# A change to a kernel

A Trainium2 kernel in raw Bass. Each change is traced through the code before it is run; then its result is given, and at the end why.

## The inputs

From the reference program:

~~~python
kernel_name = 'mk_conv_seq_d2_conv_nchw96_r4_490bd8'
~~~

The reference program's inputs, by name, type and shape:

~~~text
x: float32 [4, 24, 64, 64]
L0_conv_rpb_table: float32 [225, 3]
L0_conv_qkv_w: float32 [72, 24]
L0_conv_qkv_b: float32 [72]
L0_conv_proj_w: float32 [24, 24]
L0_conv_proj_b: float32 [24]
L0_conv_norm1_g: float32 [24]
L0_conv_norm1_b: float32 [24]
L0_conv_norm2_g: float32 [24]
L0_conv_norm2_b: float32 [24]
L0_conv_pin_w: float32 [126, 24]
L0_conv_dw_w: float32 [126, 1, 3, 3]
L0_conv_pout_w: float32 [24, 63]
L1_conv_w1: float32 [24, 24]
L1_conv_b1: float32 [24]
L1_conv_g1: float32 [24]
L1_conv_be1: float32 [24]
L1_conv_m1: float32 [24]
L1_conv_v1: float32 [24]
L1_conv_wg: float32 [48, 48]
L1_conv_bg: float32 [48]
L1_conv_gg: float32 [48]
L1_conv_beg: float32 [48]
L1_conv_mg: float32 [48]
L1_conv_vg: float32 [48]
L1_conv_w2: float32 [24, 48]
L1_conv_b2: float32 [24]
L1_conv_g2: float32 [24]
L1_conv_be2: float32 [24]
L1_conv_m2: float32 [24]
L1_conv_v2: float32 [24]
L1_conv_wf1: float32 [96, 24]
L1_conv_bf1: float32 [96]
L1_conv_wf2: float32 [24, 96]
L1_conv_bf2: float32 [24]
~~~

## The kernel

This version passes the check below. Parts that the changes do not touch are left out, as marked.

~~~python
from contextlib import ExitStack
import concourse.bass as bass
from concourse import mybir
F32 = mybir.dt.float32
F32R = mybir.dt.float32r
ALU = mybir.AluOpType
ACT = mybir.ActivationFunctionType
AX = mybir.AxisListType
B, C, H, W = 4, 24, 64, 64
NT = H * W
WS, SHIFT = 8, 4
NH, HD = 3, 8
HID = 63
BC = B * C
G2 = 2 * C
F4 = 4 * C
CH = 512
NCH = NT // CH
WT = WS * WS
NREG = 4
KX = BC + 1 + NREG
TOK = CH // 128
GR = TOK * B
TAP_RUNS = (((0, 0, 3), (3, 3, 2)), ((0, 6, 3), (3, 5, 1)))
TA, TB = 5, 4
MASKED = -100.0
LN_EPS, BN_EPS = 1e-5, 1e-5
PACK = {
# ... lines 29 to 40 left out
PACK_W = _at
PACK_LOADS = (0, PACK_AT["rpb"], PACK_AT["wproj"], PACK_W)
(V_N1G, V_N1B, V_B1, V_G1, V_BE1, V_M1, V_V1, V_B2, V_G2, V_BE2, V_M2, V_V2, V_BF2, V_BNEPS) = range(14)
PAD = 128
PLANES4, PLANES5 = (((m + 1) * WS - SHIFT) * W * C // NT for m in (4, 5))
PLACES = (((0, 0), (0, 1)), ((0, 2), (1, 2)), ((1, 1), (1, 0)))
VW = 2 * 2 * HD + 2
def build(nc, xw, xt, feat, pack, out):
    scratch = nc.dram_tensor("scratch", [B, PAD + C * NT + PAD], F32, kind="Internal").ap()
    with ExitStack() as ctx:
        def sb(stack, name, shape, dt=F32):
            return stack.enter_context(nc.sbuf_tensor(name, shape, dt))
        def sem(name):
            return ctx.enter_context(nc.semaphore(name))
        psum = ctx.enter_context(nc.psum_tensor("psum", [128, 8 * 512], F32))
        def bank(n, cols=512):
            return psum[:, 512 * n:512 * n + cols]
        pk = sb(ctx, "pk", [128, PACK_W])
        x1 = sb(ctx, "x1", [BC, H, W])
        small = sb(ctx, "small", [128, 16])
        wca = sb(ctx, "wca", [C * TA, 128])
        wcb = sb(ctx, "wcb", [C * TB, 128])
        sta = sb(ctx, "sta", [C * TA, 2, NT])
        stb = sb(ctx, "stb", [C * TB, 2, NT])
        def wt(name, c0=0, c1=None):
            r, c = PACK[name]
            a = PACK_AT[name]
            return pk[0:r, a + c0:a + (c if c1 is None else c1)]
        def vec(n):
            return wt("vecs", n, n + 1)
        wf1r = sb(ctx, "wf1r", [BC, 2, B * F4], F32R)
        stacked = [sta[0:BC, 0, :], stb[0:BC, 0, :]]
        att = ExitStack()
        xin = sb(att, "xin", [KX, NT])
        xtok = sb(att, "xtok", [128, NCH, GR * C])
        biasr = sb(att, "biasr", [128, 2, 2, NH * WT], F32R)
        posr = sb(att, "posr", [128, 128], F32R)
        cen = sb(att, "cen", [128, 2, GR, C])
        cen2 = sb(att, "cen2", [128, 2, GR, C])
# ... lines 80 to 89 left out
        stq = sb(att, "stq", [128, 2, 2, WS, 128])
# ... lines 91 to 100 left out
        late = ExitStack()
# ... lines 102 to 108 left out
        xj = sb(late, "xj", [BC, 2, CH])
        gg = sb(late, "gg", [BC, 2, 2, CH])
        x3 = sb(late, "x3", [BC, 2, CH])
        x3r = sb(late, "x3r", [BC, 2, 2, CH], F32R)
        gf = sb(late, "gf", [128, 2, 3, CH])
        yo = sb(late, "yo", [BC, 2, CH])
        late.close()
        first_x_in, x_in, channels_in, rows_in = (sem(n) for n in ("first_x_in", "x_in", "channels_in", "rows_in"))
        first_in, bias_in, weights_in = sem("first_in"), sem("bias_in"), sem("weights_in")
        zeroed = sem("zeroed")
        bias_high, bias_ready = sem("bias_high"), sem("bias_ready")
        roots_ready, folding, folded = sem("roots_ready"), sem("folding"), sem("folded")
        shift_made, shift_ready = sem("shift_made"), sem("shift_ready")
        sum_ready, cen_ready, sqr_ready, ssq_ready, var_ready, rstd_ready, xhat_ready, xs_turned, xs_ready = (
# ... lines 123 to 132 left out
        y_stored = [sem(f"y_stored{par}") for par in range(2)]
# ... lines 134 to 137 left out
        rz_ready, ot_ready, out_turned, mt_ready, projected, x1s_ready, x1_ready = (
            sem(n) for n in ("rz_ready", "ot_ready", "out_turned", "mt_ready", "projected", "x1s_ready", "x1_ready"))
        bordered = sem("bordered")
        pads_in, stack_in, edged = sem("pads_in"), [sem(f"stack_in{j}") for j in range(2)], sem("edged")
        conv_made, gelu_ready, gated_ready = sem("conv_made"), sem("gelu_ready"), sem("gated_ready")
        pout_made, x2_ready, w1_made, h_ready = sem("pout_made"), sem("x2_ready"), sem("w1_made"), sem("h_ready")
        h_doubled = sem("h_doubled")
        wf1_high, x3_sum, x3_high = sem("wf1_high"), sem("x3_sum"), sem("x3_high")
        hpart_ready, hmin_ready = sem("hpart_ready"), sem("hmin_ready")
        near_ready, xj_ready, wg_made, gg_ready = (
            sem(n) for n in ("near_ready", "xj_ready", "wg_made", "gg_ready"))
        w2_made, x3_ready, wf1_made, gf_ready, wf2_made, yo_ready = (
            sem(n) for n in ("w2_made", "x3_ready", "wf1_made", "gf_ready", "wf2_made", "yo_ready"))
        xj_in = [sem(f"xj_in{par}") for par in range(2)]
        stored = [sem(f"stored{par}") for par in range(2)]
        S1, T1, S2, T2, SG, TG, BF = 0, 1, 2, 3, 4, 5, 6
        R1, R2, RG, ROOT = 9, 10, 11, 12
        def col(n, rows=BC):
            return small[0:rows, n:n + 1]
        def wait(eng, s, count):
            if isinstance(count, int) and count <= 0:
                return
            eng.wait_ge(s, count)
        def chunk(buf, n):
            return buf[:, bass.ts(n, CH)]
        def keys_of(i, par):
            base = kmv[:, par, 0, i, :]
            dst = bass.AP(base.tensor, base.offset, [
                base.ap[0], [2 * NH * WT, WS // 2], [NH * WT + (NH - 1 - 2 * i) * WT, 2], [1, WT]])
            return dst, bank(7).rearrange("p (w e t) -> p w e t", e=2, t=WT)
        def gain_of(m):
            if isinstance(m, int) and m == NCH - 1:
                return xhat[:, :, :].rearrange("p k (b c) -> p (k b) c", c=C)
            return gained[:, :, :]
        def shift_of(par):
            shift = wt("shift2").unsqueeze(1).unsqueeze(1).to_broadcast([128, TOK, B, C])
            return (ytok[:, par].rearrange("p b (k c) -> p k b c", c=C),
                    cen2[:, par].rearrange("p (k b) c -> p k b c", b=B), shift)
        RUNS = tuple((stack, k, t, n) for stack, runs in zip((sta, stb), TAP_RUNS) for k, t, n in runs)
        def y_count(m):
            return 16 * (m // 2 + 2)
        def load_copies(queue, b, runs, c0, c1):
            for stack, k, t, n in runs:
                src = scratch[b]
                off = PAD + (t // 3 - 1) * W + t % 3 - 1 + c0 * NT
                src = bass.AP(src.tensor, src.offset + off, [[NT, c1 - c0], [1, n], [1, NT]])
                queue.dma_start(stack[C * k + n * c0:C * k + n * c1, b % 2, :], src).then_inc(stack_in[b % 2], 16)
        def stack_count(b):
            return 16 * len(RUNS) * (b // 2 + 1 + 2 * (b % 2 == 0))
        block = ctx.enter_context(nc.Block())
        @block.sync
        def _(sp):
            tokens = xtok[:, :, :].rearrange("p m n -> p (m n)")
            two = 2 * GR * C
            p0, p1, p2, p3 = PACK_LOADS
            sp.dma_start(tokens[:, 0:two], xt[:, 0:two]).then_inc(first_x_in, 16)
            sp.dma_start(pk[:, p0:p1], pack[:, p0:p1]).then_inc(first_in, 16)
            sp.dma_start(xin[BC:KX, :], feat).then_inc(rows_in, 16)
            sp.dma_start(pk[:, p1:p2], pack[:, p1:p2]).then_inc(bias_in, 16)
            sp.dma_start(tokens[:, two:], xt[:, two:]).then_inc(x_in, 16)
            sp.dma_start(pk[:, p2:p3], pack[:, p2:p3]).then_inc(weights_in, 16)
            sp.dma_start(xin[0:BC, :], xw).then_inc(channels_in, 16)
            sp.dma_start(bass.AP(scratch.tensor, 0, [[2 * PAD + C * NT, B], [PAD + C * NT, 2], [1, PAD]]),
                         feat[0:1, 0:2 * B * PAD].rearrange("o (b e n) -> (o b) e n", b=B, e=2))\
                .then_inc(pads_in, 16)
            def store_y(m, par):
                if isinstance(m, int) and m == NCH - 1:
                    sp.wait_ge(last_y, 1)
                else:
                    sp.wait_ge(y_ready, m + 1)
                at = (8 * m - SHIFT) * W
                parts = [(slice(0, 128), at, y_stored[par])]
                if isinstance(m, int) and m == 0:
                    parts = [(slice(0, 64), NT + at, wrap_stored), (slice(64, 128), 0, y_stored[par])]
                for own, token, done in parts:
                    if done is not wrap_stored and len(parts) > 1:
                        sp.wait_ge(wrap_stored, 16)
                    count = TOK * (own.stop - own.start)
                    dst = scratch[:, PAD:PAD + C * NT].rearrange("b (t c) -> b t c", c=C)[:, bass.ds(token, count), :]
# ... lines 217 to 223 left out
            for m in (4, 5):
                sp.wait_ge(y_stored[m % 2], y_count(m))
            load_copies(sp, 0, RUNS, PLANES4, PLANES5)
            store_y(6, 0)
            store_y(7, 1)
            for m in (6, 7):
                sp.wait_ge(y_stored[m % 2], y_count(m))
            load_copies(sp, 0, RUNS[:2], PLANES5, C)
            for b in range(1, B):
                if b >= 2:
                    sp.wait_ge(conv_made, NCH * (b - 1))
                load_copies(sp, b, RUNS, 0, C)
            out_rows = out.rearrange("b c h w -> (b c) (h w)")
            def place_xj(c):
                sp.wait_ge(xj_ready, c + 1)
                for p in range(2):
                    own, other = slice(G2 * p, G2 * p + G2), slice(G2 * (1 - p), G2 * (1 - p) + G2)
                    sp.dma_start(chunk(stacked[p], c)[other], xj[own, c % 2, :]).then_inc(xj_in[c % 2], 16)
            place_xj(1)
            for c in range(NCH):
                if c + 2 < NCH:
                    place_xj(c + 2)
                sp.wait_ge(yo_ready, c + 1)
                sp.dma_start(out_rows[:, c * CH:(c + 1) * CH], yo[:, c % 2, :]).then_inc(stored[c % 2], 16)
            for par in range(2):
                sp.wait_ge(stored[par], 16 * NCH // 2)
        @block.gpsimd
        def _(pool):
            g = nc.gpsimd
            g.memset(stq[:], 0.0)
            g.memset(power[:], -0.5).then_inc(y_stored[0], 16)
            g.memset(mt[:], 1.0).then_inc(y_stored[1], 16)
            g.memset(val[:], 0.0).then_inc(zeroed, 1)
            pool.wait_ge(zeroed, 1)
            blocks = val[:, :, :, :, :, :].rearrange("k a t p n c -> k (a t p n) c")
            for x in range(2):
                l = g.memset(blocks[64 * x:64 * x + 64, :, 2 * 2 * HD + x:2 * 2 * HD + x + 1], 1.0)
            l.then_inc(zeroed, 1)
            pool.wait_ge(zeroed, 2)
            def root(k, n, varied, done):
                pool.wait_ge(varied, n)
                g.tensor_tensor(rstd[:, k, :], var[:, k, :], power[:, :], ALU.pow).then_inc(done, 1)
            def with_gain(m, par):
                pool.wait_ge(cen2_ready, m + 1)
                g.tensor_tensor(gained[:, :, :], cen2[:, par],
                                wt("gain2").unsqueeze(1).to_broadcast([128, GR, C]), ALU.mult)\
                    .then_inc(gained_ready, 1)
            def second_norm(i, par):
                m = 2 * i + par
                with_gain(m, par)
                if not (isinstance(m, int) and m >= 6):
                    root(1, m + 1, var2_ready, rstd2_ready)
                pool.wait_ge(norm2_ready, m + 1)
                pool.wait_ge(y_stored[par], 16 * (i + 1))
                g.tensor_tensor(*shift_of(par), ALU.add).then_inc(y_ready, 1)
            def keep_x1(m, par):
                pool.wait_ge(x1s_ready, m + 1)
                r0 = 8 * m - SHIFT
                if isinstance(m, int) and m == 0:
                    g.tensor_copy(x1[:, H - SHIFT:H, :], x1s[:, par, 0:SHIFT])
                    g.tensor_copy(x1[:, 0:8 - SHIFT, :], x1s[:, par, SHIFT:8]).then_inc(x1_ready, 1)
                else:
                    g.tensor_copy(x1[:, bass.ds(r0, 8), :], x1s[:, par]).then_inc(x1_ready, 1)
            pool.wait_ge(weights_in, 16)
            def step(i, par, first=True, before=True, second=True):
                m = 2 * i + par
                if first:
                    root(0, m + 3, var_ready, rstd_ready)
                if second:
                    second_norm(i - 1, par)
                if before:
                    keep_x1(m - 1, 1 - par)
# ... lines 296 to 303 left out
            keep_x1(7, 1)
            def sub_near(i, par):
                c = 2 * i + par
                pool.wait_ge(near_ready, 2 * (c + 1))
                if isinstance(c, int) and c == 2:
                    pool.wait_ge(wg_made, 2)
                else:
                    wait(pool, xj_in[par], 32 * (i - 1 + par))
                g.tensor_tensor(xj[:, par, :], chunk(stacked[0], c), near[:, par].rearrange("p r w -> p (r w)"),
                                ALU.subtract).then_inc(xj_ready, 1)
            sub_near(0, 1)
            sub_near(1, 0)
            sub_near(1, 1)
            with pool.Fori(2, 4) as i:
                for par in range(2):
                    sub_near(i, par)
        @block.tensor
        def _(pe):
            mm = nc.tensor.matmul
            def make_qk(m, par):
                pe.wait_ge(xs_ready, m + 1)
                wait(pe, rows_ready, m + 1)
                wait(pe, x1s_ready, m - 2)
                mm(bank(6), wt("wq"), xs[:, par, :], start=True, stop=True).then_inc(q_made, 1)
                mm(bank(7), wt("wk"), xs[:, par, :], start=True, stop=True).then_inc(k_made, 1)
            def make_v(m, par):
                for odd, (free, made) in enumerate(((stq_ready, v0_made), (kmv_ready, v1_made))):
                    pe.wait_ge(free, m + 1)
                    for w in range(WS // 2):
                        t0 = (2 * w + odd) * WT
                        l = mm(bank(6 + odd)[0:WT, BC * w:BC * w + BC], xs[:, par, t0:t0 + WT], wt("wv"),
                               start=True, stop=True)
                    l.then_inc(made, 1)
            def turn_xhat(m):
                pe.wait_ge(xhat_ready, m + 1)
                for k in range(TOK):
                    l = nc.tensor.transpose(bank(7)[0:BC, 128 * k:128 * k + 128], xhat[:, k, :], wt("eye"))
                l.then_inc(xs_turned, 1)
            def turn_x1(m, par):
                pe.wait_ge(x1s_ready, m + 1)
                rows = x1s[:, par].rearrange("b r w -> b (r w)").rearrange("b (p k) -> b k p", k=TOK)
                for k in range(TOK):
                    l = nc.tensor.transpose(bank(7)[:, BC * k:BC * k + BC], rows[:, k, :],
                                            wt("eye", 0, BC)[0:BC])
                l.then_inc(x1_turned, 1)
# ... lines 349 to 361 left out
            def turn(t, w0):
                pe.wait_ge(diff_ready, 2 * (t + 1))
                wait(pe, probs_ready, t)
                for p in range(2):
                    for k in range(3):
                        at = 384 * p + 128 * k
                        l = nc.tensor.transpose(psum[:, 1024 + at:1024 + at + 128],
                                                diff[:, (w0 // 2) % 2, p, 128 * k:128 * k + 128], wt("eye"))
                l.then_inc(turned, 1)
# ... lines 371 to 384 left out
            def turn_out(m, par):
                pe.wait_ge(ot_ready, 2 * m + 2)
                flat = ot[:, par].rearrange("k a n c -> k (a n c)")
                for k in range(4):
                    l = nc.tensor.transpose(bank(6)[0:BC, 128 * k:128 * k + 128], flat[:, BC * k:BC * k + BC],
                                            wt("eye"))
                l.then_inc(out_turned, 1)
            def project(m):
                pe.wait_ge(mt_ready, m + 1)
                src = mt[:, :].rearrange("k (t j q) -> k j t q", j=2, q=WT)
                dst = bank(6)[0:BC].rearrange("k (t e q) -> k e t q", e=2, q=WT)
                for e in range(2):
                    for j in range(2):
                        at = BC * (2 * e + j)
                        l = mm(dst[:, e], wt("wproj", at, at + BC), src[:, j], start=(j == 0), stop=(j == 1))
                l.then_inc(projected, 1)
            def attend(m, par, coming=True, after=True, before=True, second=True):
                for l in range(4):
                    t = 4 * m + l
                    if after or l < 3:
                        turn(t + 1, (2 * l + 2) % WS)
                    if after or l < 2:
                        for e in range(2):
                            if l < 2:
                                scores(m, 2 * l + 4 + e, par)
                            else:
                                scores(m + 1, 2 * l - 4 + e, 1 - par)
                    if l == 0 and after:
                        make_qk(m + 1, 1 - par)
                    if l == 1 and after:
                        make_v(m + 1, 1 - par)
                    if l == 2:
                        pe.wait_ge(val_ready, m + 2 if after else m + 1)
                        if before:
                            turn_out(m - 1, 1 - par)
                        if second:
                            turn_x1(m - 2, par)
                    if l == 3:
                        if before:
                            project(m - 1)
                        if coming:
                            if second:
                                pe.wait_ge(cen2_ready, m - 1)
                            turn_xhat(m + 2)
                    mix(m, l, par)
# ... lines 430 to 459 left out
            def gated_out(n):
                pe.wait_ge(gated_ready, (B - 1) * NCH + n + 1)
                wait(pe, x2_ready, n - 1)
                for p in range(2):
                    l = mm(bank(4 + n % 2)[0:BC], wt("pout", BC * p, BC * p + BC), chunk(gated[:, p, :], n),
                           start=(p == 0), stop=(p == 1))
                l.then_inc(pout_made, 1)
            def first_product(n):
                pe.wait_ge(x2_ready, n + 1)
                wait(pe, h_doubled, n - 1)
                mm(bank(6 + n % 2)[0:BC], wt("w1"), chunk(x2, n), start=True, stop=True).then_inc(w1_made, 1)
            for b in range(B):
                pe.wait_ge(edged, b + 1)
# ... lines 473 to 485 left out
            def grapher_in_first():
                for p in range(2):
                    mm(bank(p)[0:BC], wt("wgh", BC * p, BC * p + BC), chunk(stacked[0], 0), start=True, stop=False)
                pe.wait_ge(xj_ready, 1)
                for p in range(2):
                    mm(bank(p)[0:BC], wt("wgx", BC * p, BC * p + BC), xj[:, 0, :], start=False, stop=True)\
                        .then_inc(wg_made, 1)
            def grapher_in(i, par):
                pe.wait_ge(xj_in[par], 32 * (i + par))
                wait(pe, gg_ready, 2 * (2 * i + par))
                for p in range(2):
                    mm(bank(p)[0:BC], wt("wg", BC * p, BC * p + BC), chunk(stacked[p], 2 * i + par),
                       start=True, stop=True).then_inc(wg_made, 1)
            def grapher_out(c, par):
                wait(pe, x3_ready, c)
                for p in range(2):
                    pe.wait_ge(gg_ready, 2 * c + p + 1)
                    l = mm(bank(2)[0:BC], wt("w2", BC * p, BC * p + BC), gg[:, par, p, :],
                           start=(p == 0), stop=(p == 1))
                l.then_inc(w2_made, 1)
            def mlp_in(c, par):
                pe.wait_ge(x3_ready, c + 1)
                wait(pe, gf_ready, 3 * c)
                for f in range(3):
                    for n, (part, x_part) in enumerate(((0, 0), (1, 0), (0, 1))):
                        l = mm(bank(3 + f), wf1r[:, part, 128 * f:128 * f + 128], x3r[:, par, x_part, :],
                               start=(n == 0), stop=(n == 2))
                    l.then_inc(wf1_made, 1)
            def mlp_out(c, par):
                wait(pe, yo_ready, c)
                for f in range(3):
                    pe.wait_ge(gf_ready, 3 * c + f + 1)
                    l = mm(bank(6)[0:BC], wt("wf2", BC * f, BC * f + BC), gf[:, par, f, :],
                           start=(f == 0), stop=(f == 2))
                l.then_inc(wf2_made, 1)
            for f in range(3):
                l = mm(bank(3)[:, f:f + 1], wt("wf1", 128 * f, 128 * f + 128), col(T2), start=True, stop=True)
            l.then_inc(shift_made, 1)
            grapher_in_first()
            pe.wait_ge(h_doubled, NCH)
            grapher_out(0, 0)
            grapher_in(0, 1)
            mlp_in(0, 0)
            with pe.Fori(0, 3) as i:
                for u in range(2):
                    c = 2 * i + 1 + u
                    par = (1 + u) % 2
                    grapher_out(c, par)
                    mlp_out(c - 1, 1 - par)
                    grapher_in(i + 1, u)
                    mlp_in(c, par)
            grapher_out(7, 1)
            mlp_out(6, 0)
            mlp_in(7, 1)
            mlp_out(7, 1)
        @block.scalar
        def _(act):
            a = nc.scalar.activation
            def square(k, m, par, centred, done):
                act.wait_ge(centred, m + 1)
                if k == 0:
                    wait(act, ssq_ready, m)
                a(sqr[:, k], (cen2 if k else cen)[:, par], ACT.Square).then_inc(done, 1)
            def take_xs(m, par):
                act.wait_ge(xs_turned, m + 1)
                wait(act, v1_made, m - 1)
                a(xs[0:BC, par, :], bank(7)[0:BC], ACT.Identity, bias=vec(V_N1B), scale=vec(V_N1G))\
                    .then_inc(xs_ready, 1)
# ... lines 554 to 569 left out
            def take_v(m, par):
                wait(act, mixed, 4 * (m - 1))
                act.wait_ge(v0_made, m + 1)
                act.wait_ge(v1_made, m + 1)
                for k, halves in enumerate(PLACES):
                    for x, (odd, i) in enumerate(halves):
                        v = bank(6 + odd)[0:WT, 0:4 * BC].rearrange("k (x j c) -> k x j c", j=2, c=C)
                        dst = val[64 * x:64 * x + 64, par, :, :, k, 0:4 * HD]\
                            .rearrange("k t p (j c) -> k (t p) j c", j=2)[:, :, :, HD * x:HD * x + HD]
                        l = a(dst, v[:, :, :, HD * i:HD * i + HD], ACT.Copy)
                l.then_inc(val_ready, 1)
            def take_out(m):
                act.wait_ge(out_turned, m + 1)
                wait(act, projected, m)
                a(mt[0:BC, :], bank(6)[0:BC], ACT.Copy).then_inc(mt_ready, 1)
            def exps(t, pp):
                act.wait_ge(turned, t + 1)
                wait(act, mixed, t - 1)
                a(pt[:, pp, :], psum[:, 1024:1024 + 768], ACT.Exp).then_inc(probs_ready, 1)
            def attend(m, par, coming=True, after=True, before=True, second=True):
                for l in range(4):
                    if after or l < 3:
                        exps(4 * m + l + 1, (l + 1) % 2)
                    if l == 0 and after:
                        take_qk(m + 1, 1 - par)
                    if l == 1:
                        if coming:
                            square(0, m + 2, par, cen_ready, sqr_ready)
                        if after:
                            take_v(m + 1, 1 - par)
                    if l == 2 and before:
                        take_out(m - 1)
                    if l == 3:
                        if second:
                            square(1, m - 2, par, cen2_ready, sqr2_ready)
                        if coming:
                            take_xs(m + 2, par)
                    if l == 3 and not after:
                        act.wait_ge(pads_in, 16)
                        for n in (3, 4):
                            act.wait_ge(y_stored[n % 2], y_count(n))
                        load_copies(act, 0, RUNS, 0, PLANES4)
# ... lines 612 to 618 left out
            a(col(R2), vec(V_V2), ACT.Sqrt, bias=vec(V_BNEPS))
            a(col(RG), wt("vecs_g", 4, 5), ACT.Sqrt, bias=vec(V_BNEPS)).then_inc(roots_ready, 1)
            take_xs(0, 0)
            act.wait_ge(zeroed, 2)
# ... lines 623 to 640 left out
            for m in (6, 7):
                act.wait_ge(y_stored[m % 2], y_count(m))
            load_copies(act, 0, RUNS[2:], PLANES5, C)
            def normed(n):
                act.wait_ge(w1_made, n + 1)
                for x, done in zip(stacked, (h_ready, h_doubled)):
                    a(chunk(x, n), bank(6 + n % 2)[0:BC], ACT.Identity, bias=col(T1), scale=col(S1)).then_inc(done, 1)
            act.wait_ge(folded, 1)
            for u in range(B * NCH):
                act.wait_ge(conv_made, u + 1)
                wait(act, gated_ready, u - 3)
                a(gel[:, u % 4, :], bank(u % 4)[0:64], ACT.Gelu).then_inc(gelu_ready, 1)
                c = u - (B - 1) * NCH
                if c >= 2:
                    normed(c - 2)
            normed(NCH - 2)
            normed(NCH - 1)
            def gelu_g(c, par):
                wait(act, w2_made, c - 1)
                for p in range(2):
                    act.wait_ge(wg_made, 2 * c + p + 1)
                    a(gg[:, par, p, :], bank(p)[0:BC], ACT.Gelu, bias=col(TG), scale=col(SG)).then_inc(gg_ready, 1)
            def gelu_f(c, par):
                wait(act, wf2_made, c - 1)
                for f in range(3):
                    act.wait_ge(wf1_made, 3 * c + f + 1)
                    a(gf[:, par, f, :], bank(3 + f), ACT.Gelu, bias=small[:, BF + f:BF + f + 1]).then_inc(gf_ready, 1)
            gelu_g(0, 0)
            act.wait_ge(shift_ready, 1)
            def gelus(i):
                for u in range(2):
                    gelu_g(2 * i + u + 1, 1 - u)
                    gelu_f(2 * i + u, u)
# ... lines 674 to 680 left out
        def _(dve):
# ... lines 682 to 701 left out
            def variance(k, m):
                squared_, summed, done = ((sqr_ready, ssq_ready, var_ready), (sqr2_ready, ssq2_ready, var2_ready))[k]
                dve.wait_ge(squared_, m + 1)
                v.tensor_reduce(squares[:, k, :], sqr[:, k], AX.X, ALU.add).then_inc(summed, 1)
                dve.wait_ge(summed, m + 1)
                v.tensor_scalar(var[:, k, :], squares[:, k, :], 1.0 / C, LN_EPS, ALU.mult, ALU.add).then_inc(done, 1)
# ... lines 708 to 725 left out
                def by_head(w):
                    return bank(w % 2, 2 * NH * WT).rearrange("p (g k) -> p g k", k=WT)
# ... lines 728 to 765 left out
            def copy_rows(m, par):
                wait(dve, v1_made, m - 1)
                v.tensor_copy(xs[BC:KX, par, :], chunk(xin[BC:KX], m)).then_inc(rows_ready, 1)
            def attend(m, par, coming=True, after=True, before=True, second=True):
                def ahead(l):
                    if after or l < 2:
                        subtract_max(m if l < 2 else m + 1, (2 * l + 4) % WS)
                ahead(0)
                if not after:
                    normalise(1, m - 3, 1 - par)
                if before:
                    divide(m - 1, 1, 1 - par)
                if coming:
                    centre(0, m + 2, par)
                ahead(1)
                if coming:
                    variance(0, m + 2)
                    copy_rows(m + 2, par)
                ahead(2)
                divide(m, 0, par)
                if coming:
                    normalise(0, m + 2, par)
                if second:
                    centre(1, m - 2, par)
                ahead(3)
                if second:
                    variance(1, m - 2)
                if before:
                    residual(m - 1, 1 - par)
                if not after:
                    divide(m, 1, par)
                if second and not (isinstance(m, int) and after):
                    normalise(1, m - 2, par)
# ... lines 799 to 832 left out
            dve.wait_ge(roots_ready, 1)
            v.reciprocal(small[0:BC, R1:RG + 1], small[0:BC, R1:RG + 1]).then_inc(folding, 1)
            dve.wait_ge(folding, 1)
            norms = ((S1, R1, vec(V_G1), vec(V_B1), vec(V_M1), vec(V_BE1), T1),
# ... lines 837 to 839 left out
                v.tensor_tensor(col(s), col(r), gain, ALU.mult)
                l = v.tensor_tensor(col(t), b0, mean, ALU.subtract)
            l.then_inc(folding, 1)
            dve.wait_ge(folding, 2)
            for s, r, gain, b0, mean, beta, t in norms:
                l = v.scalar_tensor_tensor(col(t), col(t), col(s), beta, ALU.mult, ALU.add)
            v.tensor_copy(wf1r[:, 0, :], wt("wf1")).then_inc(wf1_high, 1)
            dve.wait_ge(wf1_high, 1)
            v.tensor_tensor(wf1r[:, 1, :], wt("wf1"), wf1r[:, 0, :].bitcast(F32), ALU.subtract)
            v.tensor_tensor(wca[:, :], wt("pina"), wt("dwa"), ALU.mult)
            v.tensor_tensor(wcb[:, :], wt("pinb"), wt("dwb"), ALU.mult).then_inc(folded, 1)
            attend(1, 1, second=False)
            with dve.Fori(1, 3) as i:
                attend(2 * i, 0)
                attend(2 * i + 1, 1)
# ... lines 855 to 864 left out
                .then_inc(gained_ready, 1)
            variance(1, 7)
            normalise(1, 7, 1)
            dve.wait_ge(norm2_ready, NCH)
            dve.wait_ge(y_stored[1], y_count(5))
            v.tensor_tensor(*shift_of(1), ALU.add).then_inc(last_y, 1)
            def edges(b):
                j = b % 2
                dve.wait_ge(stack_in[j], stack_count(b))
                v.memset(sta[0:3 * C, j, 0:W], 0.0)
                v.memset(stb[0:3 * C, j, NT - W:NT], 0.0).then_inc(bordered, 1)
                dve.wait_ge(bordered, b + 1)
                for n, (stack, rows) in enumerate(((sta, C * TA), (stb, C * TB))):
                    image = stack[:, j].rearrange("k (h w) -> k h w", w=W)
                    for side, w in enumerate((0, W - 1)):
                        l = v.tensor_scalar(image[:, :, w:w + 1], image[:, :, w:w + 1],
                                            wt("edge", 2 * n + side, 2 * n + side + 1)[0:rows], None, ALU.mult)
                l.then_inc(edged, 1)
            def row_minima(n):
                v.tensor_reduce(wmin[:, 8 * n:8 * n + 8, :],
                                chunk(stacked[0], n).rearrange("p (r x q) -> p r q x", q=2, x=W // 2), AX.X, ALU.min)
            def parity_minima(n):
                dve.wait_ge(h_ready, n + 1)
                here = chunk(stacked[0], n)
                part = hmin if n == 0 else hpart[:, n % 2]
                v.tensor_reduce(part[:, :, :], here.rearrange("p (r q w) -> p q w r", q=2, w=W), AX.X, ALU.min)\
                    .then_inc(hpart_ready, 1)
                if n < NCH - 3:
                    row_minima(n)
                if n:
                    dve.wait_ge(hpart_ready, n + 1)
                    v.tensor_tensor(hmin[:, :, :], hmin[:, :, :], hpart[:, n % 2], ALU.min).then_inc(hmin_ready, 1)
                    dve.wait_ge(hmin_ready, n)
            def nearest(c, par):
                wait(dve, xj_ready, c - 1)
                for q in range(2):
                    wm = wmin[:, bass.ts(c, 8), :].rearrange("p (r q) x -> p q r x", q=2)[:, q]
                    v.tensor_tensor(near[:, par].rearrange("p (r q) (w x) -> p q r w x", q=2, x=2)[:, q],
                                    hmin[:, q, :].rearrange("p (w x) -> p w x", x=2).unsqueeze(1)
                                    .to_broadcast([BC, 4, W // 2, 2]),
                                    wm.unsqueeze(2).to_broadcast([BC, 4, W // 2, 2]), ALU.min)\
                        .then_inc(near_ready, 1)
            def second_residual(n):
                dve.wait_ge(pout_made, n + 1)
                if n == 0:
                    dve.wait_ge(x1_ready, NCH)
                v.tensor_tensor(chunk(x2, n), bank(4 + n % 2)[0:BC],
                                x1[:, 8 * n:8 * n + 8, :].rearrange("p r w -> p (r w)"), ALU.add)\
                    .then_inc(x2_ready, 1)
            edges(0)
            for b in range(B):
                for c in range(NCH):
# ... lines 917 to 930 left out
            nearest(0, 0)
            dve.wait_ge(near_ready, 2)
            v.tensor_tensor(xj[:, 0, :], chunk(stacked[0], 0), near[:, 0].rearrange("p r w -> p (r w)"),
                            ALU.subtract).then_inc(xj_ready, 1)
            nearest(1, 1)
            for n in range(NCH - 3, NCH):
                row_minima(n)
            dve.wait_ge(shift_made, 1)
            v.tensor_tensor(small[:, BF:BF + 3], bank(3)[:, 0:3], wt("bf1"), ALU.add).then_inc(shift_ready, 1)
            def add_shortcut(c, par):
                dve.wait_ge(w2_made, c + 1)
                v.scalar_tensor_tensor(x3[:, par, :], bank(2)[0:BC], col(S2), chunk(x2, c), ALU.mult, ALU.add)\
                    .then_inc(x3_sum, 1)
                dve.wait_ge(x3_sum, c + 1)
                wait(dve, wf1_made, 3 * (c - 1))
                v.tensor_copy(x3r[:, par, 0, :], x3[:, par, :]).then_inc(x3_high, 1)
                dve.wait_ge(x3_high, c + 1)
                v.tensor_tensor(x3r[:, par, 1, :], x3[:, par, :], x3r[:, par, 0, :].bitcast(F32), ALU.subtract)\
                    .then_inc(x3_ready, 1)
            def finish(i, par):
                dve.wait_ge(wf2_made, 2 * i + par + 1)
                wait(dve, stored[par], 16 * i)
                v.tensor_scalar(yo[:, par, :], bank(6)[0:BC], vec(V_BF2), None, ALU.add).then_inc(yo_ready, 1)
            add_shortcut(0, 0)
            def two_chunks(i):
                for u in range(2):
                    c, par = 2 * i + 1 + u, 1 - u
                    nearest(c + 1, 1 - par)
                    add_shortcut(c, par)
                    finish(i, u)
            two_chunks(0)
            with dve.Fori(1, 3) as i:
                two_chunks(i)
            add_shortcut(7, 1)
            finish(3, 0)
            finish(3, 1)
    return nc
def lay_out(a):
    import numpy as np
    f = np.float32
    img, half = np.arange(B), np.arange(2)
    def blocks(w, rows=None, cols=None):
        o, n = w.shape
        m = np.zeros((B * n, B * o), f)
        for b in range(B):
            m[n * b:n * b + n, o * b:o * b + o] = w.T
        return m
    def stack_rows(n):
        return [(slice(C * k + j, C * (k + count), count), t + j)
                for k, t, count in TAP_RUNS[n] for j in range(count)]
# ... lines 981 to 1026 left out
    p["posi"][:] = np.tile(np.eye(WT, dtype=f), (2, 2))
# ... lines 1028 to 1031 left out
    for n, name in enumerate(per_channel):
        p["vecs"][:, n] = np.tile(a[name], B)
    p["gain2"][:], p["shift2"][:] = a["L0_conv_norm2_g"], a["L0_conv_norm2_b"]
    p["vecs"][:, V_BNEPS] = BN_EPS
    for n, name in enumerate(["bg", "gg", "beg", "mg", "vg"]):
        p["vecs_g"][:, n] = np.tile(a["L1_conv_" + name], 2)
    p["bf1"][:] = np.tile(a["L1_conv_bf1"], B).reshape(3, 128).T
    pin, taps = a["L0_conv_pin_w"], a["L0_conv_dw_w"].reshape(2 * HID, 9)
    for part in range(2):
# ... lines 1041 to 1056 left out
def kernel(**inputs):
    import numpy as np
    import concourse.bacc as bacc
    from concourse.bass_utils import run_bass_kernel_spmd
    arrays = lay_out({name: np.asarray(value) for name, value in inputs.items()})
    nc = bacc.Bacc("TRN2", target_bir_lowering=False, num_devices=1)
    args = [nc.dram_tensor(n, v.shape, F32, kind="ExternalInput").ap() for n, v in arrays.items()]
    out = nc.dram_tensor("out", (B, C, H, W), F32, kind="ExternalOutput").ap()
    build(nc, *args, out)
    return run_bass_kernel_spmd(nc, [arrays], core_ids=[0]).results[0]["out"]
~~~

## The check

Each version is built for the chip and then run in the instruction-level simulator with its race detector on. The run must end, and the outputs must be finite and agree with the reference within bounds. A version can fail by a data race, a semaphore race, a deadlock, NaN or inf, wrong values, a read of memory that it has not written, or a refusal by the build. The simulator fills memory that was never written with NaN and refuses most reads of bytes that still belong to an earlier tile.

## Change 1, to the kernel above

~~~diff
--- before.py
+++ after.py
@@ -56,7 +56,6 @@
         def bank(n, cols=512):
             return psum[:, 512 * n:512 * n + cols]
         pk = sb(ctx, "pk", [128, PACK_W])
-        x1 = sb(ctx, "x1", [BC, H, W])
         small = sb(ctx, "small", [128, 16])
         wca = sb(ctx, "wca", [C * TA, 128])
         wcb = sb(ctx, "wcb", [C * TB, 128])
@@ -68,8 +67,9 @@
             return pk[0:r, a + c0:a + (c if c1 is None else c1)]
         def vec(n):
             return wt("vecs", n, n + 1)
-        wf1r = sb(ctx, "wf1r", [BC, 2, B * F4], F32R)
         stacked = [sta[0:BC, 0, :], stb[0:BC, 0, :]]
+        until_x2 = ExitStack()
+        x1 = sb(until_x2, "x1", [BC, H, W])
         att = ExitStack()
         xin = sb(att, "xin", [KX, NT])
         xtok = sb(att, "xtok", [128, NCH, GR * C])
@@ -112,7 +112,15 @@
         x3r = sb(late, "x3r", [BC, 2, 2, CH], F32R)
         gf = sb(late, "gf", [128, 2, 3, CH])
         yo = sb(late, "yo", [BC, 2, CH])
+        wf1r = sb(late, "wf1r", [BC, 2, B * F4], F32R)
+        wf2r = sb(late, "wf2r", [128, 2, 3 * BC], F32R)
+        w2r = sb(late, "w2r", [BC, 2, 2 * BC], F32R)
         late.close()
+        until_x2.close()
+        hidden = ExitStack()
+        ggr = sb(hidden, "ggr", [BC, 2, 2, 2, CH], F32R)
+        gfr = sb(hidden, "gfr", [128, 2, 3, 2, CH], F32R)
+        hidden.close()
         first_x_in, x_in, channels_in, rows_in = (sem(n) for n in ("first_x_in", "x_in", "channels_in", "rows_in"))
         first_in, bias_in, weights_in = sem("first_in"), sem("bias_in"), sem("weights_in")
         zeroed = sem("zeroed")
@@ -142,12 +150,13 @@
         conv_made, gelu_ready, gated_ready = sem("conv_made"), sem("gelu_ready"), sem("gated_ready")
         pout_made, x2_ready, w1_made, h_ready = sem("pout_made"), sem("x2_ready"), sem("w1_made"), sem("h_ready")
         h_doubled = sem("h_doubled")
-        wf1_high, x3_sum, x3_high = sem("wf1_high"), sem("x3_sum"), sem("x3_high")
+        gg_full, gg_high, gf_full, gf_high = (sem(n) for n in ("gg_full", "gg_high", "gf_full", "gf_high"))
+        weights_high, x3_sum, x3_high = sem("weights_high"), sem("x3_sum"), sem("x3_high")
         hpart_ready, hmin_ready = sem("hpart_ready"), sem("hmin_ready")
-        near_ready, xj_ready, wg_made, gg_ready = (
-            sem(n) for n in ("near_ready", "xj_ready", "wg_made", "gg_ready"))
-        w2_made, x3_ready, wf1_made, gf_ready, wf2_made, yo_ready = (
-            sem(n) for n in ("w2_made", "x3_ready", "wf1_made", "gf_ready", "wf2_made", "yo_ready"))
+        near_ready, xj_ready, wg_made = sem("near_ready"), sem("xj_ready"), sem("wg_made")
+        gg_low = [sem(f"gg_low{p}") for p in range(2)]
+        w2_made, x3_ready, wf1_made, gf_low, wf2_made, yo_ready = (
+            sem(n) for n in ("w2_made", "x3_ready", "wf1_made", "gf_low", "wf2_made", "yo_ready"))
         xj_in = [sem(f"xj_in{par}") for par in range(2)]
         stored = [sem(f"stored{par}") for par in range(2)]
         S1, T1, S2, T2, SG, TG, BF = 0, 1, 2, 3, 4, 5, 6
@@ -240,17 +249,19 @@
                     own, other = slice(G2 * p, G2 * p + G2), slice(G2 * (1 - p), G2 * (1 - p) + G2)
                     sp.dma_start(chunk(stacked[p], c)[other], xj[own, c % 2, :]).then_inc(xj_in[c % 2], 16)
             place_xj(1)
+            place_xj(2)
             for c in range(NCH):
-                if c + 2 < NCH:
-                    place_xj(c + 2)
+                if c + 3 < NCH:
+                    place_xj(c + 3)
                 sp.wait_ge(yo_ready, c + 1)
                 sp.dma_start(out_rows[:, c * CH:(c + 1) * CH], yo[:, c % 2, :]).then_inc(stored[c % 2], 16)
             for par in range(2):
-                sp.wait_ge(stored[par], 16 * NCH // 2)
+                sp.wait_ge(stored[par], 16 * (NCH // 2 + 1))
         @block.gpsimd
         def _(pool):
             g = nc.gpsimd
-            g.memset(stq[:], 0.0)
+            for par in range(2):
+                g.memset(stq[:, par], 0.0).then_inc(stored[par], 16)
             g.memset(power[:], -0.5).then_inc(y_stored[0], 16)
             g.memset(mt[:], 1.0).then_inc(y_stored[1], 16)
             g.memset(val[:], 0.0).then_inc(zeroed, 1)
@@ -311,12 +322,22 @@
                     wait(pool, xj_in[par], 32 * (i - 1 + par))
                 g.tensor_tensor(xj[:, par, :], chunk(stacked[0], c), near[:, par].rearrange("p r w -> p (r w)"),
                                 ALU.subtract).then_inc(xj_ready, 1)
+            def low_g(c, par):
+                pool.wait_ge(gg_high, 2 * c + 2)
+                g.tensor_tensor(ggr[:, par, 1, 1, :], gg[:, par, 1, :], ggr[:, par, 1, 0, :].bitcast(F32),
+                                ALU.subtract).then_inc(gg_low[1], 1)
             sub_near(0, 1)
+            low_g(0, 0)
             sub_near(1, 0)
+            low_g(1, 1)
             sub_near(1, 1)
+            low_g(2, 0)
             with pool.Fori(2, 4) as i:
-                for par in range(2):
-                    sub_near(i, par)
+                sub_near(i, 0)
+                low_g(2 * i - 1, 1)
+                sub_near(i, 1)
+                low_g(2 * i, 0)
+            low_g(7, 1)
         @block.tensor
         def _(pe):
             mm = nc.tensor.matmul
@@ -492,31 +513,34 @@
                         .then_inc(wg_made, 1)
             def grapher_in(i, par):
                 pe.wait_ge(xj_in[par], 32 * (i + par))
-                wait(pe, gg_ready, 2 * (2 * i + par))
+                wait(pe, gg_full, 2 * (2 * i + par))
                 for p in range(2):
                     mm(bank(p)[0:BC], wt("wg", BC * p, BC * p + BC), chunk(stacked[p], 2 * i + par),
                        start=True, stop=True).then_inc(wg_made, 1)
+            PARTS = ((0, 0), (1, 0), (0, 1))
             def grapher_out(c, par):
                 wait(pe, x3_ready, c)
                 for p in range(2):
-                    pe.wait_ge(gg_ready, 2 * c + p + 1)
-                    l = mm(bank(2)[0:BC], wt("w2", BC * p, BC * p + BC), gg[:, par, p, :],
-                           start=(p == 0), stop=(p == 1))
+                    pe.wait_ge(gg_low[p], c + 1)
+                    for n, (part, g_part) in enumerate(PARTS):
+                        l = mm(bank(2)[0:BC], w2r[:, part, BC * p:BC * p + BC], ggr[:, par, p, g_part, :],
+                               start=(p == 0 and n == 0), stop=(p == 1 and n == 2))
                 l.then_inc(w2_made, 1)
             def mlp_in(c, par):
                 pe.wait_ge(x3_ready, c + 1)
-                wait(pe, gf_ready, 3 * c)
+                wait(pe, gf_full, 3 * c)
                 for f in range(3):
-                    for n, (part, x_part) in enumerate(((0, 0), (1, 0), (0, 1))):
+                    for n, (part, x_part) in enumerate(PARTS):
                         l = mm(bank(3 + f), wf1r[:, part, 128 * f:128 * f + 128], x3r[:, par, x_part, :],
                                start=(n == 0), stop=(n == 2))
                     l.then_inc(wf1_made, 1)
             def mlp_out(c, par):
                 wait(pe, yo_ready, c)
                 for f in range(3):
-                    pe.wait_ge(gf_ready, 3 * c + f + 1)
-                    l = mm(bank(6)[0:BC], wt("wf2", BC * f, BC * f + BC), gf[:, par, f, :],
-                           start=(f == 0), stop=(f == 2))
+                    pe.wait_ge(gf_low, 3 * c + f + 1)
+                    for n, (part, g_part) in enumerate(PARTS):
+                        l = mm(bank(6)[0:BC], wf2r[:, part, BC * f:BC * f + BC], gfr[:, par, f, g_part, :],
+                               start=(f == 0 and n == 0), stop=(f == 2 and n == 2))
                 l.then_inc(wf2_made, 1)
             for f in range(3):
                 l = mm(bank(3)[:, f:f + 1], wt("wf1", 128 * f, 128 * f + 128), col(T2), start=True, stop=True)
@@ -526,17 +550,22 @@
             grapher_out(0, 0)
             grapher_in(0, 1)
             mlp_in(0, 0)
-            with pe.Fori(0, 3) as i:
-                for u in range(2):
-                    c = 2 * i + 1 + u
-                    par = (1 + u) % 2
-                    grapher_out(c, par)
-                    mlp_out(c - 1, 1 - par)
-                    grapher_in(i + 1, u)
-                    mlp_in(c, par)
+            def chunk_step(i, u, before=True):
+                c, par = 2 * i + 1 + u, 1 - u
+                grapher_out(c, par)
+                grapher_in(i + 1, u)
+                if before:
+                    mlp_out(c - 2, par)
+                mlp_in(c, par)
+            chunk_step(0, 0, before=False)
+            chunk_step(0, 1)
+            with pe.Fori(1, 3) as i:
+                chunk_step(i, 0)
+                chunk_step(i, 1)
             grapher_out(7, 1)
+            mlp_out(5, 1)
+            mlp_in(7, 1)
             mlp_out(6, 0)
-            mlp_in(7, 1)
             mlp_out(7, 1)
         @block.scalar
         def _(act):
@@ -659,12 +688,18 @@
                 wait(act, w2_made, c - 1)
                 for p in range(2):
                     act.wait_ge(wg_made, 2 * c + p + 1)
-                    a(gg[:, par, p, :], bank(p)[0:BC], ACT.Gelu, bias=col(TG), scale=col(SG)).then_inc(gg_ready, 1)
+                    a(gg[:, par, p, :], bank(p)[0:BC], ACT.Gelu, bias=col(TG), scale=col(SG)).then_inc(gg_full, 1)
+                for p in range(2):
+                    act.wait_ge(gg_full, 2 * c + p + 1)
+                    a(ggr[:, par, p, 0, :], gg[:, par, p, :], ACT.Copy).then_inc(gg_high, 1)
             def gelu_f(c, par):
                 wait(act, wf2_made, c - 1)
                 for f in range(3):
                     act.wait_ge(wf1_made, 3 * c + f + 1)
-                    a(gf[:, par, f, :], bank(3 + f), ACT.Gelu, bias=small[:, BF + f:BF + f + 1]).then_inc(gf_ready, 1)
+                    a(gf[:, par, f, :], bank(3 + f), ACT.Gelu, bias=small[:, BF + f:BF + f + 1]).then_inc(gf_full, 1)
+                for f in range(3):
+                    act.wait_ge(gf_full, 3 * c + f + 1)
+                    a(gfr[:, par, f, 0, :], gf[:, par, f, :], ACT.Copy).then_inc(gf_high, 1)
             gelu_g(0, 0)
             act.wait_ge(shift_ready, 1)
             def gelus(i):
@@ -843,9 +878,6 @@
             dve.wait_ge(folding, 2)
             for s, r, gain, b0, mean, beta, t in norms:
                 l = v.scalar_tensor_tensor(col(t), col(t), col(s), beta, ALU.mult, ALU.add)
-            v.tensor_copy(wf1r[:, 0, :], wt("wf1")).then_inc(wf1_high, 1)
-            dve.wait_ge(wf1_high, 1)
-            v.tensor_tensor(wf1r[:, 1, :], wt("wf1"), wf1r[:, 0, :].bitcast(F32), ALU.subtract)
             v.tensor_tensor(wca[:, :], wt("pina"), wt("dwa"), ALU.mult)
             v.tensor_tensor(wcb[:, :], wt("pinb"), wt("dwb"), ALU.mult).then_inc(folded, 1)
             attend(1, 1, second=False)
@@ -868,6 +900,16 @@
             dve.wait_ge(norm2_ready, NCH)
             dve.wait_ge(y_stored[1], y_count(5))
             v.tensor_tensor(*shift_of(1), ALU.add).then_inc(last_y, 1)
+            for m in (6, 7):
+                dve.wait_ge(y_stored[m % 2], y_count(m))
+            dve.wait_ge(x1_ready, NCH)
+            split = ((wf1r, "wf1"), (wf2r, "wf2"), (w2r, "w2"))
+            for parts, name in split:
+                l = v.tensor_copy(parts[:, 0, :], wt(name))
+            l.then_inc(weights_high, 1)
+            dve.wait_ge(weights_high, 1)
+            for parts, name in split:
+                v.tensor_tensor(parts[:, 1, :], wt(name), parts[:, 0, :].bitcast(F32), ALU.subtract)
             def edges(b):
                 j = b % 2
                 dve.wait_ge(stack_in[j], stack_count(b))
@@ -906,8 +948,6 @@
                         .then_inc(near_ready, 1)
             def second_residual(n):
                 dve.wait_ge(pout_made, n + 1)
-                if n == 0:
-                    dve.wait_ge(x1_ready, NCH)
                 v.tensor_tensor(chunk(x2, n), bank(4 + n % 2)[0:BC],
                                 x1[:, 8 * n:8 * n + 8, :].rearrange("p r w -> p (r w)"), ALU.add)\
                     .then_inc(x2_ready, 1)
@@ -949,19 +989,37 @@
                     .then_inc(x3_ready, 1)
             def finish(i, par):
                 dve.wait_ge(wf2_made, 2 * i + par + 1)
-                wait(dve, stored[par], 16 * i)
+                dve.wait_ge(stored[par], 16 * (i + 1))
                 v.tensor_scalar(yo[:, par, :], bank(6)[0:BC], vec(V_BF2), None, ALU.add).then_inc(yo_ready, 1)
+            def low_g(c, par):
+                dve.wait_ge(gg_high, 2 * c + 1)
+                v.tensor_tensor(ggr[:, par, 0, 1, :], gg[:, par, 0, :], ggr[:, par, 0, 0, :].bitcast(F32),
+                                ALU.subtract).then_inc(gg_low[0], 1)
+            def low_f(c, par):
+                for f in range(3):
+                    dve.wait_ge(gf_high, 3 * c + f + 1)
+                    v.tensor_tensor(gfr[:, par, f, 1, :], gf[:, par, f, :], gfr[:, par, f, 0, :].bitcast(F32),
+                                    ALU.subtract).then_inc(gf_low, 1)
+            def chunk_step(i, u, before=True):
+                c, par = 2 * i + 1 + u, 1 - u
+                nearest(c + 1, 1 - par)
+                low_g(c, par)
+                add_shortcut(c, par)
+                low_f(c - 1, 1 - par)
+                if before:
+                    finish(i if u else i - 1, par)
+            low_g(0, 0)
             add_shortcut(0, 0)
-            def two_chunks(i):
-                for u in range(2):
-                    c, par = 2 * i + 1 + u, 1 - u
-                    nearest(c + 1, 1 - par)
-                    add_shortcut(c, par)
-                    finish(i, u)
-            two_chunks(0)
+            chunk_step(0, 0, before=False)
+            chunk_step(0, 1)
             with dve.Fori(1, 3) as i:
-                two_chunks(i)
+                chunk_step(i, 0)
+                chunk_step(i, 1)
+            low_g(7, 1)
             add_shortcut(7, 1)
+            low_f(6, 0)
+            finish(2, 1)
+            low_f(7, 1)
             finish(3, 0)
             finish(3, 1)
     return nc
~~~

### Trace

1. Hunks in order.
- `x1` (16384 B) moves to a stack `until_x2` just below `att`.
- `wf1r` (3072 B) leaves the permanent part and joins new `wf2r` (2304 B) and `w2r` (1536 B) at the end of `late`.
- `hidden`, opened after both closes, holds `ggr` (16384 B) and `gfr` (24576 B).
- Semaphores: `gg_full`, `gg_high`, `gg_low[2]`, `gf_full`, `gf_high`, `gf_low`, `weights_high`.
- SP places xj three chunks ahead; `stored` ends at 16*5.
- Pool's `stq` memset is split, adding 16 to each `stored`; Pool gains `low_g`.
- PE: split products into banks 2 and 6, with `mlp_out` two chunks behind.
- ACT: a Copy after each Gelu. DVE: weight splits after `last_y`, then `low_g`, `low_f` and a later `finish`.

2. Does `ggr` land on live bytes? It begins where `x1` began and has its exact size. The last reader of `x1` is `second_residual(7)` on DVE. The first writer is ACT in `gelu_g(0,0)`, after `wg_made` 1. That matmul follows `pe.wait_ge(xj_ready, 1)`, whose increment is a later DVE instruction, itself behind `near_ready` 2. DVE is strict FIFO and the chain is by completion, so those reads are over.

3. `gfr` covers the first 24576 B of `late`, whose first buffers are declared in lines 102 to 108, left out. `gated`, with `chunk(gated[:, p, :], n)` for n to 7, needs 32 KiB and would cover `gfr` if it stands first; it is dead once `x2_ready` reaches 8. `x2` in that place would be damaged, since `add_shortcut` reads it to the end. The order is not printed, so no fault follows.

4. Space. The growth of `late` is 6912 B and what lies below `att` and `late` loses 3072 B. The sizes of `att`, `PACK_W` and the early `late` buffers are not all printed, so the total cannot be formed.

5. Weights over `att` bytes. Before the copies DVE waits for `y_stored` at `y_count(6)` = `y_count(7)` = 80: one memset and four stores per parity (m = 0, 2, 4, 6 and 1, 3, 5, 7). That ends the `ytok` DMA reads. `x1_ready` 8 ends Pool's reads of `x1s`. PE and ACT work on `att` feeds `var2_ready` and `norm2_ready` for m = 7, already met. Could these waits deadlock? `store_y(7)` needs `last_y`, incremented just above, and `store_y(6)` needs Pool's `y_ready`. Neither needs `edges`. The moved `x1_ready` wait precedes every `second_residual`.

6. Are the split weights written before use? `weights_high` is on the third copy, and the FIFO covers the first two. The low parts precede DVE's `gg_low[0]`, `x3_ready` and `gf_low`, the waits of `grapher_out`, `mlp_in` and `mlp_out` respectively. Each name has its writer.

7. `stored`. The memset gives 16. `finish(0,0)` waits 16; `finish(1,0)` waits 32, the memset plus chunk 0's store. Chunk 2's store needs `yo_ready` 3, so two stores of one parity are never in flight together when that wait is tested. `finish(3,par)` waits 64 and SP ends at 80. The Trainium skill's DMA page asks that a DMA semaphore be 0 at first DMA use. Here it is 16, but `y_stored` takes 16 from Pool's `power` and `mt` memsets before its DMAs and `y_count` counts on it, so this mixture is already run by the printed kernel.

8. Chunk indices. PE: `chunk_step(0,0)` is c = 1 with no `mlp_out`; c = 2 gives `mlp_out(0)`; the loop gives c = 3 to 6 with `mlp_out` 1 to 4; the tail gives 5, 6, 7. DVE `finish`: 0 at c = 2; i = 1 gives 1, 2; i = 2 gives 3, 4; the tail gives 5, 6, 7. Pool `low_g`: 0, 1, 2, then 3, 4, 5, 6, then 7. All eight appear, in order, on both sides.

9. Deadlock at the start? ACT runs g0, g1, f0, g2, f1 (the rest of the loop is left out). PE `grapher_out(1)` needs both `gg_low` at 2. DVE gets there after `nearest(2)`; Pool after `sub_near(1,0)`, which needs `wg_made` 2, already met. `grapher_in(1,0)` needs `xj_in[0]` 32, from `place_xj(2)`, issued before any `yo_ready` wait. `mlp_in(1)` needs `gf_full` 3 and `x3_ready` 2. DVE's `low_f(0)` needs `gf_high` 3, from `mlp_in(0)`. All proceed.

10. Middle, c = 3. `grapher_in(2,0)` needs chunk 4 placed. SP issues it at c = 1, after storing yo 0; `finish(0,0)` stands at the end of DVE's c = 2 step and needs `wf2_made` 1, from PE's `mlp_out(0)` before `mlp_in(2)`. `mlp_out(0)` needs `gf_low` 3, done in DVE's c = 1 step. No cycle. Pool's `sub_near` for chunk 4 waits `xj_in[0]` 32, and chunk 5 waits `xj_in[1]` 64, chunk 3's placement.

11. Last. g7 needs `w2_made` 6 and `wg_made` 16, both from PE's c = 6 step. After `grapher_out(7)`, `mlp_out(5)` needs `gf_low` 18 (DVE's c = 6 step) and `yo_ready` 5 (`finish(2,0)`). `mlp_in(7)` needs `x3_ready` 8, after DVE `low_g(7)`, and `gf_full` 21. `mlp_out(6)` needs `low_f(6)` and `finish(2,1)`; `mlp_out(7)` follows likewise.

12. Reuse of slots. `gelu_g(c)` overwrites `gg` and `ggr` after `w2_made` c-1; that matmul c-2 waited on both `gg_low`, so the Pool and DVE readers are finished. `gelu_f(c)` waits `wf2_made` c-1, with the same chain through `gf_low`. Banks 0 and 1 are rewritten after `gg_full` 2c, banks 3 to 5 after `gf_full` 3c, bank 2 after `x3_ready` c, bank 6 after `yo_ready` c. `x3r` is rewritten after `wf1_made` 3(c-1).

13. Can an increment be mistaken? `gg_high` comes only from ACT, in order; 2c+1 means part 0 and 2c+2 part 1. `gg_low` is split by engine: Pool raises [1], DVE [0]. On ACT each Copy waits for its own Gelu through `gg_full` or `gf_full`.

14. Operands. Pool's `low_g` touches SBUF only. PE receives F32R on both sides; high and low parts are written to F32R tiles, and the low part subtracts a bitcast high part, as `x3r` does. Bank 2 starts at p = 0, n = 0 and stops at p = 1, n = 2: six products, one group. Bank 6 has nine in one group. Only low times low is dropped, which is small.

15. Early placement. `place_xj(2)` writes stacked chunk 2 after `xj_ready` 3, so Pool's read of it is over. ACT's doubled write of chunk 2 precedes its `h_ready` for chunk 7, which DVE awaited. Row minima of chunks 5 to 7 precede `nearest(5)`, hence their placement.

16. No fault appears in the printed lines. The riskiest new access is `gfr` over the start of `late`; its layout is unseen, while the `ggr` part is closed by `pe.wait_ge(xj_ready, 1)`. Space is the other residual risk. The forecast is a pass.

Verdict before the run: it passes the check (chance of passing: 82 in 100).

### Result

The version passed the check.

## Why change 1 passed

A near version deadlocked:

~~~text
DeadlockException: Deadlock detected!
simulate(): machine quiescent with 6 timeline(s) still parked — deadlock:
  Core 0: DVE waits for PE, PE waits for SP, SP waits for DVE.
  The program has branches, so an instruction said to be still to come may never run.
  Core 0: DVE is stuck at I-3232 (EventSemaphore, just before kernel.py:992): wf2_made (Sem192) is 0 and must be >= 1. PE I-1496 (Matmult, kernel.py:541) would add 1, but comes 11 instructions after I-1482, where PE is stuck; 5 more instructions would add to it.
[cut]
~~~

From that version to this one:

~~~diff
--- before.py
+++ after.py
@@ -250,7 +250,8 @@
                     sp.dma_start(chunk(stacked[p], c)[other], xj[own, c % 2, :]).then_inc(xj_in[c % 2], 16)
             place_xj(1)
+            place_xj(2)
             for c in range(NCH):
-                if c + 2 < NCH:
-                    place_xj(c + 2)
+                if c + 3 < NCH:
+                    place_xj(c + 3)
                 sp.wait_ge(yo_ready, c + 1)
                 sp.dma_start(out_rows[:, c * CH:(c + 1) * CH], yo[:, c % 2, :]).then_inc(stored[c % 2], 16)
~~~

The code's counts decide it. In the new order, PE's `chunk_step(0, 1)` runs `grapher_out(2, 0)`, then `grapher_in(1, 1)`, and only then `mlp_out(0, 0)`. `grapher_in(1, 1)` needs `xj_in[1]` at 32*(1+1) = 64, that is, chunks 1 and 3 placed. DVE's `finish(0, 0)`, which makes `yo_ready` 1, needs `wf2_made` 1 from that `mlp_out`. Chunk 3 must therefore be placed before SP waits for `yo_ready` 1. The added `place_xj(2)` and `place_xj(c + 3)` do this: trip c = 0 issues chunk 3 ahead of `sp.wait_ge(yo_ready, c + 1)`. Its own need, `xj_ready` 4, comes from Pool's `sub_near(1, 1)` after DVE's `nearest(3, 1)`, and both stand ahead of any output.

In the near version trip 0 placed only chunk 2, and chunk 3 waited for trip 1, behind `yo_ready` 1. The message gives exactly that ring: "DVE waits for PE, PE waits for SP, SP waits for DVE", with `wf2_made` 0 where 1 is needed. It does not name the waits of PE and SP in the printed part; by the counts they are likely `xj_in[1]` at 64 and `yo_ready` at 1. The older kernel, also two ahead, was protected because `mlp_out(c - 1, 1 - par)` stood before `grapher_in(i + 1, u)`.

The trace in hindsight. The forecast was right. Steps 9 and 10 came nearest: they cleared `grapher_in(1,0)` and `grapher_in(2,0)` but skipped `grapher_in(1, 1)`, the one trip where the near version stops. One step is false. Step 11 says of `w2_made` 6 and `wg_made` 16 "both from PE's c = 6 step"; `w2_made` 6 is raised by `grapher_out(5)`, in the c = 5 step, and only `wg_made` 16 belongs to c = 6. No deadlock follows. The pass settles for the simulator the doubts of steps 3 and 4: the unseen start of `late` under `gfr`, and space. Step 7 leaned on the printed kernel for a Pool increment before a DMA semaphore's first DMA use; on a chip that is not run.

To carry over. When a consumer is moved behind the next chunk's input in a software pipeline, count for every early trip whether the queue that both feeds inputs and stores outputs issues that input before it waits for the delayed output.
